# A change to a kernel

A Trainium2 kernel in raw Bass. Each change is traced through the code before it is run; then its result is given, and at the end why.

## The inputs

The reference program's inputs, by name, type and shape:

~~~text
x: float32 [2, 1024, 256]
ctx_1024: float32 [2, 77, 256]
fside_1x16xSxS2_0: float32 [1, 16, 1024, 77]
mask_BxS2_bk0: bool [2, 77]
g_xattn: float32 [4]
g_ffn: float32 [4]
L0_xattn_Wq: float32 [256, 256]
L0_xattn_bq: float32 [256]
L0_xattn_Wk: float32 [256, 256]
L0_xattn_bk: float32 [256]
L0_xattn_Wv: float32 [256, 256]
L0_xattn_bv: float32 [256]
L0_xattn_Wp: float32 [256, 256]
L0_xattn_bp: float32 [256]
L0_ffn_W_fc: float32 [1024, 256]
L0_ffn_b_fc: float32 [1024]
L0_ffn_A_fc: float32 [16, 256]
L0_ffn_B_fc: float32 [1024, 16]
L0_ffn_W_proj: float32 [256, 1024]
L0_ffn_b_proj: float32 [256]
L0_ffn_A_proj: float32 [16, 1024]
L0_ffn_B_proj: float32 [256, 16]
L1_xattn_W_a: float32 [256, 256]
L1_xattn_W_p: float32 [100, 256]
L1_xattn_V_p: float32 [1, 100]
L1_ffn_ln_g: float32 [256]
L1_ffn_ln_b: float32 [256]
L1_ffn_w_qkv_l: float32 [256, 1536]
L1_ffn_w_out_l: float32 [512, 256]
L1_ffn_null_q: float32 [256]
L1_ffn_rt_q: float32 [1, 256]
L1_ffn_rt_kv: float32 [1, 256]
L1_ffn_rms_g: float32 [256]
L1_ffn_w_q_h: float32 [256, 512]
L1_ffn_w_kv_h: float32 [256, 8, 128]
L1_ffn_null_kv: float32 [2, 8, 64]
L1_ffn_w_out_h: float32 [512, 256]
L2_xattn_w_sim: float32 [768]
L2_xattn_b_sim: float32 [1]
L2_xattn_W_qv: float32 [1024, 256]
L2_xattn_b_qv: float32 [256]
L2_ffn_wf: float32 [256, 256]
L2_ffn_uf: float32 [256, 256]
L2_ffn_bf: float32 [256]
L2_ffn_wi: float32 [256, 256]
L2_ffn_ui: float32 [256, 256]
L2_ffn_bi: float32 [256]
L2_ffn_wc: float32 [256, 256]
L2_ffn_uc: float32 [256, 256]
L2_ffn_bc: float32 [256]
L2_ffn_wo: float32 [256, 256]
L2_ffn_uo: float32 [256, 256]
L2_ffn_bo: float32 [256]
L2_ffn_in_c: float32 [256]
L3_xattn_q_w: float32 [256, 256]
L3_xattn_q_b: float32 [256]
L3_xattn_k_w: float32 [256, 256]
L3_xattn_k_b: float32 [256]
L3_xattn_v_w: float32 [256, 256]
L3_xattn_v_b: float32 [256]
L3_xattn_o_w: float32 [256, 256]
L3_xattn_o_b: float32 [256]
L3_ffn_gate_w: float32 [16, 256]
L3_ffn_w1: float32 [16, 256, 128]
L3_ffn_w3: float32 [16, 256, 128]
L3_ffn_w2: float32 [16, 128, 256]
~~~

## The kernel

This version passes the check below. Parts that the changes do not touch are left out, as marked.

~~~python
from contextlib import ExitStack
import numpy as np
import concourse.bass as bass
from concourse import mybir
F32 = mybir.dt.float32
BF16 = mybir.dt.bfloat16
U8 = mybir.dt.uint8
I32 = mybir.dt.int32
ALU = mybir.AluOpType
ACT = mybir.ActivationFunctionType
AX = mybir.AxisListType
P = 128
B, S, D = 2, 1024, 256
NT = B * S // P
HT = S // P
DC = D // P
# ... lines 17 to 21 left out
SK = {"A": SC + 1, "G": SC}
# ... lines 23 to 27 left out
HDH = H8 * DH
WINDOW = 64
HC = HDH // P
NQ, NKV = 256, 512
FETCH, SEQ_CAP = 9.0 / 8.0, 2048
NE, TOP, INTER = 16, 4, 128
# ... lines 34 to 52 left out
def columns(pack):
    at, out = 0, {}
# ... lines 55 to 60 left out
        self.eng, self.sem, self.base, self.k, self.i, self.per = eng, sem, 0, 0, None, 0
# ... lines 62 to 111 left out
def done(layer, name):
    total = 0
    for each, count in TOTALS[name].items():
        if each == layer:
            return total
        total += count
def build(nc, ins, out):
    ctx = ExitStack()
    with ctx:
        def sb(name, shape, dt=F32):
            return ctx.enter_context(nc.sbuf_tensor(name, shape, dt))
        sems = {}
        def sem(name):
            if name not in sems:
                sems[name] = ctx.enter_context(nc.semaphore(name))
            return sems[name]
# ... lines 128 to 131 left out
        mean = sb("mean", [P, NT, 1])
# ... lines 133 to 164 left out
        ps = ctx.enter_context(nc.psum_tensor("ps", [P, 8, 512], F32))
        ident = pk["const"]["ident"]
# ... lines 167 to 188 left out
        NVB, NCHUNK = len(VBLOCKS), 5
        SHIFT_AT = 162
        shifted = sb("shifted", [P, 420])
        KV = carve([("kbd", (DC, B, HPC * SC)), ("vflat", (NVB, B * DC, HB32)), ("vs", (B * DC, P))], hflat)
# ... lines 193 to 203 left out
        S_TILES, HPT = 4, 2
# ... lines 205 to 216 left out
        def s_psum(u):
            at = u % 2 * HPT * SC
# ... lines 219 to 251 left out
        def heads16_pe(pe, L):
# ... lines 253 to 270 left out
            def spread_values(part):
# ... lines 272 to 275 left out
                for k in range(NVB // 2):
                    r, g = VBLOCKS[part * NVB // 2 + k]
                    for j in range(2):
                        h = 2 * g + j
                        at = SHIFT_AT + r * P - h * SK[L]
# ... lines 281 to 284 left out
            def turn_x(n):
                if n == 1:
                    pe.wait_ge(s("xT_ready"), 1 + done(L, "xT_ready"))
                if n >= 2:
                    pe.wait_ge(s("pT_ready"), 2 * (2 * n - 4) + 1 + done(L, "pT_ready"))
                for b in range(B):
                    pe.wait_ge(s("xn_ready"), nth(n, B, b) + done(L, "xn_ready"))
                    for c in range(DC):
                        mm = nc.tensor.transpose(ps[:, XT_BANK, c * D + b * P:c * D + (b + 1) * P],
                                                 A["xn"][:, b, c * P:(c + 1) * P], ident)
                mm.then_inc(s("xT_ps"), 1)
            def queries(n, co):
                pe.wait_ge(s("xT_ready"), nth(n, 1, 0) + done(L, "xT_ready"))
# ... lines 298 to 307 left out
            def scores(g):
# ... lines 309 to 319 left out
                for c in range(DC):
                    at = c * HPT * SC
# ... lines 322 to 328 left out
            def turn_p(k, xs):
# ... lines 330 to 334 left out
                pe.wait_ge(s("xT_ready"), xs + done(L, "xT_ready"))
# ... lines 336 to 415 left out
        def heads16_act(act, L):
# ... lines 417 to 422 left out
            def normed(n):
                for b in range(B):
                    t = n + b * HT
                    nc.scalar.activation(A["xn"][:, b, :], x[:, t, :], ACT.Identity, bias=A["nm"][:, t, :],
                                         scale=rstd[:, t, :]).then_inc(s("xn_ready"), 1)
            def take_x(n):
                act.wait_ge(s("xT_ps"), nth(n, 1, 0) + done(L, "xT_ps"))
                nc.scalar.copy(A["xnT"], ps[:, XT_BANK, :].rearrange("p (c n) -> p c n", c=DC)).then_inc(s("xT_ready"), 1)
# ... lines 431 to 455 left out
            def take_spread(part):
                act.wait_ge(s("kv_ps"), 3 + part + done(L, "kv_ps"))
                half = KV["vflat"][:, part * NVB // 2:(part + 1) * NVB // 2].rearrange("p k m e -> p (k m e)")
                nc.scalar.copy(half, ps[:, (CTXV_BANK, CTXK_BANK)[part], :]).then_inc(s("vs_ready"), 1)
# ... lines 460 to 562 left out
        def heads16_dve(dve, L):
# ... lines 564 to 569 left out
            def normed(n):
                for b in range(B):
                    t = n + b * HT
                    ve.tensor_scalar(A["xn"][:, b, :], x[:, t, :], mean[:, t, :], rstd[:, t, :],
                                     ALU.subtract, ALU.mult).then_inc(s("xn_ready"), 1)
# ... lines 575 to 624 left out
            dve.wait_ge(s("xT_ps"), 1 + done(L, "xT_ps"))
# ... lines 626 to 633 left out
            for g in range(NG16 + 2):
# ... lines 635 to 645 left out
                if L == "A" and g == 1:
                    dve.wait_ge(s("xT_ps"), 2 + done(L, "xT_ps"))
# ... lines 648 to 670 left out
        def norm_var_dve(dve, tiles):
            link, ve = chain_dve.link, nc.vector
            m0, m1, v0, v1 = (by_batch(stats[:, :, k])[:, :, tiles] for k in (1, 4, 2, 5))
            half, t1 = (by_batch(small[:, a:a + NT])[:, :, tiles] for a in (256, 272))
# ... lines 675 to 686 left out
        def norm_dve(dve, L, tiles=WHOLE):
            norm_var_dve(dve, tiles)
            norm_std_dve(dve, L, tiles)
        def norm_act(act, L, tiles=WHOLE):
# ... lines 691 to 701 left out
        QCOLS = 512
        ABSMAX_ROW, ABSMAX_ALL = ps[0:2, 0, 320:320 + P], ps[:, 0, 320:322]
        def ffn_quant_pool(pool, q):
            gp, link = nc.gpsimd, chain_pool.link
            j, step = divmod(q, 4)
            k, at = j // 4, j % 4 * QCOLS
# ... lines 708 to 743 left out
        def ffn_pe(pe):
            w, lo = pk["B"], pk["lora"]
# ... lines 746 to 757 left out
            def turn_x(n):
                for b in range(B):
                    pe.wait_ge(sem("xn_ready"), nth(n, B, b) + done("B", "xn_ready"))
                    for c in range(DC):
                        mm = nc.tensor.transpose(ps[:, 0, c * D + b * P:c * D + (b + 1) * P],
                                                 BW["xn"][:, b, c * P:(c + 1) * P], ident)
                mm.then_inc(sem("xT_ps"), 1)
            def pair(n, more, first=False):
                pe.wait_ge(sem("xT_ready"), nth(n, 1, 0) + done("B", "xT_ready"))
# ... lines 767 to 784 left out
                    mm.then_inc(sem("y_ps"), 1)
# ... lines 786 to 790 left out
        def ffn_act(act):
            def take_x(n):
                act.wait_ge(sem("xT_ps"), nth(n, 1, 0) + done("B", "xT_ps"))
                nc.scalar.copy(BW["xnT"], ps[:, 0, :].rearrange("p (c n) -> p c n", c=DC)).then_inc(sem("xT_ready"), 1)
# ... lines 795 to 805 left out
        def ffn_dve(dve):
            def normed(n):
                for b in range(B):
                    t = n + b * HT
                    nc.vector.tensor_scalar(BW["xn"][:, b, :], x[:, t, :], mean[:, t, :], rstd[:, t, :],
                                            ALU.subtract, ALU.mult).then_inc(sem("xn_ready"), 1)
# ... lines 812 to 816 left out
                    dve.wait_ge(sem("y_ps"), nth(n, B, b) + done("B", "y_ps"))
# ... lines 818 to 831 left out
        def local_pe(pe):
# ... lines 833 to 845 left out
            def turn_x(n):
                for b in range(B):
                    pe.wait_ge(sem("xn_ready"), n * B + b + 1 + done("C", "xn_ready"))
                    for c in range(DC):
                        mm = nc.tensor.transpose(ps[:, n % 2, c * D + b * P:c * D + (b + 1) * P],
                                                 CW["xn"][:, n % 2, b, c * P:(c + 1) * P], ident)
                mm.then_inc(sem("xT_ps"), 1)
            def project_x(n):
                pe.wait_ge(sem("xT_ready"), n + 1 + done("C", "xT_ready"))
# ... lines 855 to 864 left out
                        mm = nc.tensor.matmul(ps[:, 3 + n % 2, b * SC:(b + 1) * SC], CW["xnT"][:, n % 2, c, b * P:(b + 1) * P],
                                              CW["keys"][:, c, b * SC:(b + 1) * SC], start=c == 0, stop=c == DC - 1)
# ... lines 867 to 883 left out
                                     start=True, stop=True).then_inc(sem("y_ps"), 1)
# ... lines 885 to 895 left out
        def local_act(act):
# ... lines 897 to 900 left out
            def take_x(n):
                act.wait_ge(sem("xT_ps"), n + 1 + done("C", "xT_ps"))
                nc.scalar.copy(CW["xnT"][:, n % 2], ps[:, n % 2, :].rearrange("p (c n) -> p c n", c=DC)).then_inc(sem("xT_ready"), 1)
# ... lines 904 to 923 left out
                    act.wait_ge(sem("y_ps"), 4 * (r + 1) + done("C", "y_ps"))
# ... lines 925 to 940 left out
        def local_dve(dve):
# ... lines 942 to 947 left out
            def normed(n):
                for b in range(B):
                    t = n + b * HT
                    ve.tensor_scalar(CW["xn"][:, n % 2, b, :], x[:, t, :], mean[:, t, :], rstd[:, t, :],
                                     ALU.subtract, ALU.mult).then_inc(sem("xn_ready"), 1)
# ... lines 953 to 989 left out
                        dve.wait_ge(sem("y_ps"), (2 * g + r) * 4 + k + B + done("C", "y_ps"))
# ... lines 991 to 998 left out
            for n in range(HT - 2):
                dve.wait_ge(sem("xT_ps"), n + 1 + done("C", "xT_ps"))
# ... lines 1001 to 1021 left out
        def sim_pe(pe):
# ... lines 1023 to 1035 left out
            def turn_x(n):
                if n >= 2:
                    pe.wait_ge(sem("xT_ready"), nth(n - 2, 1, 0) + done("E", "xT_ready"))
                for b in range(B):
                    pe.wait_ge(sem("xn_ready"), nth(n, B, b) + done("E", "xn_ready"))
                    for c in range(DC):
                        mm = nc.tensor.transpose(ps[:, n % 2, c * D + b * P:c * D + (b + 1) * P],
                                                 EW["xn"][:, n % 2, b, c * P:(c + 1) * P], ident)
                mm.then_inc(sem("xT_ps"), 1)
            def similarity(n):
                pe.wait_ge(sem("xT_ready"), nth(n, 1, 0) + done("E", "xT_ready"))
                for b in range(B):
                    at = (n % 2 * B + b) * SC
# ... lines 1049 to 1052 left out
            def turn_a(i):
                pe.wait_ge(sem("E_soft"), i // EHALF + 1)
                if i < 2:
                    pe.wait_ge(sem("xT_ready"), nth(HT - 2 + i, 1, 0) + done("E", "xT_ready"))
# ... lines 1057 to 1084 left out
                mm.then_inc(sem("y_ps"), 1)
# ... lines 1086 to 1146 left out
        def sim_act(act):
# ... lines 1148 to 1159 left out
            for n in range(HT):
                act.wait_ge(sem("xT_ps"), nth(n, 1, 0) + done("E", "xT_ps"))
                nc.scalar.copy(hflat[:, n * 4 * P:(n + 1) * 4 * P], ps[:, n % 2, :]).then_inc(sem("xT_ready"), 1)
# ... lines 1163 to 1180 left out
        def sim_dve(dve):
# ... lines 1182 to 1189 left out
            def normed(n):
                if n >= 2:
                    dve.wait_ge(sem("xT_ps"), nth(n - 2, 1, 0) + done("E", "xT_ps"))
                for b in range(B):
                    t = n + b * HT
                    ve.tensor_scalar(EW["xn"][:, n % 2, b, :], x[:, t, :], mean[:, t, :], rstd[:, t, :],
                                     ALU.subtract, ALU.mult).then_inc(sem("xn_ready"), 1)
            def half(v, h):
# ... lines 1198 to 1222 left out
                    dve.wait_ge(sem("y_ps"), nth(i, B, b) + done("E", "y_ps"))
# ... lines 1224 to 1246 left out
            link(ve.tensor_tensor(EW["wrm"], EW["wr"], by_t(mean), ALU.mult))
# ... lines 1248 to 1274 left out
        GW = carve([("xn", (FJ, B, D)), ("xnT", (2, DC, B, FJ * P)), ("gate", (B, 3, DC * FJ * P)), ("c1", (DC, FJ * P)), ("c2", (DC, FJ * P)),
                    ("t", (FJ, D)), ("y", (FJ, B, D)), ("bias", (2, 3 * DC)), ("c0", (DC,))])
        FY_BANK, FU_BANK, FU0_BANK = (7, 6), 0, 1
        def rnn_pe(pe):
# ... lines 1279 to 1288 left out
            def turn_x(s):
                for j in range(FJ):
                    n = s * FJ + j
                    if j == 0 and s >= 2:
                        pe.wait_ge(sem("F_ysum_ready"), (s - 1) * FJ)
                    if j:
                        pe.wait_ge(sem("xT_ready"), n + done("F", "xT_ready"))
                    for b in range(B):
                        pe.wait_ge(sem("xn_ready"), nth(n, B, b) + done("F", "xn_ready"))
                        for c in range(DC):
                            mm = nc.tensor.transpose(ps[:, 0, c * D + b * P:c * D + (b + 1) * P],
                                                     GW["xn"][:, j, b, c * P:(c + 1) * P], ident)
                    mm.then_inc(sem("xT_ps"), 1)
# ... lines 1302 to 1309 left out
            def from_x(s, b):
                for g in range(3):
# ... lines 1312 to 1319 left out
                    mm = gate_part(b, g, "w", GW["xnT"][:, s % 2, :, b])
# ... lines 1321 to 1326 left out
            def outputs(s):
                for j in range(FJ):
# ... lines 1329 to 1332 left out
                    for b in range(B):
                        for ci in range(DC):
                            nc.tensor.matmul(ps[:, FY_BANK[j], b * D:(b + 1) * D], GW["xnT"][:, s % 2, ci, b, j * P:(j + 1) * P],
                                             w["wo"][:, ci * D:(ci + 1) * D], start=ci == 0, stop=ci == DC - 1)
                pe.wait_ge(sem("F_c2_ready"), s + 1)
                if s + 1 < FS:
                    pe.wait_ge(sem("xT_ready"), (s + 2) * FJ + done("F", "xT_ready"))
# ... lines 1340 to 1343 left out
                mm.then_inc(sem("y_ps"), FJ)
            turn_x(0)
            pe.wait_ge(sem("xT_ready"), FJ + done("F", "xT_ready"))
            for s in range(FS):
# ... lines 1348 to 1351 left out
                if s + 1 < FS:
                    turn_x(s + 1)
                from_state(s)
                if s + 1 < FS:
                    pe.wait_ge(sem("xT_ready"), (s + 2) * FJ + done("F", "xT_ready"))
            outputs(FS - 1)
        def rnn_act(act):
            def take_x(s):
                for j in range(FJ):
                    act.wait_ge(sem("xT_ps"), s * FJ + j + 1 + done("F", "xT_ps"))
                    nc.scalar.copy(GW["xnT"][:, s % 2, :, :, j * P:(j + 1) * P],
                                   ps[:, 0, :].rearrange("p (c b n) -> p c b n", c=DC, b=B)).then_inc(sem("xT_ready"), 1)
# ... lines 1364 to 1376 left out
            take_x(0)
            for s in range(FS):
# ... lines 1379 to 1381 left out
                if s + 1 < FS:
                    take_x(s + 1)
                gates_of(s, 1)
            squash(FS - 1)
        def rnn_dve(dve):
# ... lines 1387 to 1398 left out
            def normed(s):
                if s:
                    dve.wait_ge(sem("xT_ps"), s * FJ + done("F", "xT_ps"))
                for j in range(FJ):
                    for b in range(B):
                        t = s * FJ + j + b * HT
                        ve.tensor_scalar(GW["xn"][:, j, b, :], x[:, t, :], mean[:, t, :], rstd[:, t, :],
                                         ALU.subtract, ALU.mult).then_inc(sem("xn_ready"), 1)
# ... lines 1407 to 1421 left out
                dve.wait_ge(sem("y_ps"), (s + 1) * FJ + done("F", "y_ps"))
# ... lines 1423 to 1433 left out
            normed(0)
            biases()
            normed(1)
            for s in range(FS):
                gated(s, 0)
                if s:
                    summed(s - 1)
                    if s + 1 < FS:
                        normed(s + 1)
# ... lines 1443 to 1447 left out
        NG = 2 * B
# ... lines 1449 to 1459 left out
        def over_t(v):
            return v.rearrange("p (g o) -> p g o", o=1).to_broadcast([P, NG, HT])
        SPAN = S + P
        LB = carve([("xnT", (DC, SPAN)), ("kT", (HC, SPAN)), ("v", (HT, HDH))], big)
# ... lines 1464 to 1469 stand in the diff
        negrow = small[0:1, 320:320 + WINDOW]
        DEV = small[:, 400:400 + 3 * NT].rearrange("p (k n) -> p k n", k=3)
        NSLOT = NKV + NQ
        HB = carve([("sel", (B, HT, NSLOT // 2)), ("xqT", (DC, NQ)), ("xkT", (DC, NKV)), ("kT", (HC, NKV)),
                    ("v", (NKV // P, HDH))], big)
        SEL16 = HB["sel"].bitcast(mybir.dt.float16)
        slots16 = sb("slots16", [P, NKV], mybir.dt.float16)[:, :]
        token16 = sb("token16", [P, NT, 2], mybir.dt.float16)
        tokens = sb("tokens", [P, B, 2, NQ // P])
        onek = sb("onek", [P, B, NKV // P])
        lane = sb("lane", [P, 1])[:, :]
        slot_idx = sb("slot_idx", [P, B, NSLOT // P], mybir.dt.uint32)
        ONE_STEP = 2.0 ** 24
        GATHERED = [hall[:, b * NSLOT // P:(b + 1) * NSLOT // P, :] for b in range(B)]
        HWK = carve([("qT", (HC, NQ)), ("selT", (2, S)), ("p", (2, 2, NKV)), ("pT", (2, 2 * NKV)), ("oT", (HC, P)), ("routed", (2, D)),
                     ("gnull", (D,)), ("A", (2, P)), ("nsn", (2, H8)), ("top", (2, 2)), ("nm", (2, 2)), ("dn", (2, 2)), ("sum", (2, 2)),
                     ("pn", (2, 2)), ("rs", (2, 2))])
        QC, KC = NQ // P, NKV // P
        ROUNDS, SPELL, CAP = 50, 7, 60.0
# ... lines 1489 to 1495 stand in the diff
        V_BANK = [1, 2, 3, 4, 0, 7, 5, 6]
        NV = HT
        X_AT = P // 2
        def light_dve(dve):
# ... lines 1500 to 1503 left out
            half, var, mean_ = small[:, 256:256 + NT], small[:, 272:272 + NT], mean[:, :, 0]
            link(ve.tensor_tensor(var, m0, m1, ALU.add))
            link(ve.tensor_scalar(mean_, var, 0.5, None, ALU.mult))
            link(ve.tensor_tensor(half, m0, m1, ALU.subtract))
            link(ve.scalar_tensor_tensor(out=half, in0=half, scalar=0.25, in1=half, op0=ALU.mult, op1=ALU.mult))
            link(ve.tensor_tensor(var, v0, v1, ALU.add))
            link(ve.scalar_tensor_tensor(out=var, in0=var, scalar=1.0 / D, in1=half, op0=ALU.mult, op1=ALU.add))
            link(ve.tensor_scalar(DEV[:, 0, :], var, EPS, None, ALU.add))
            link(ve.tensor_scalar(DEV[:, 1, :], var, 1.0 + EPS, EPS * EPS, ALU.mult, ALU.add))
            ve.tensor_scalar(DEV[:, 2, :], var, float(D), None, ALU.mult).then_inc(sem("var"), 1)
            dve.wait_ge(sem("std"), 1 + done("D", "std"))
            link(ve.reciprocal(DEV[:, 0:2, :], DEV[:, 0:2, :]))
            sT, eT, flow = LW["sT"][0:NR], LW["eT"][0:NR], RT["flow"][0:NR]
            group, turned, which = RT["group"][0:NR], RT["turned"][0:NR], RT["which"][0:NR]
            m, c, th, part, ln, kv = (RT["col"][0:NR, j:j + 1] for j in range(6))
            level = sT[:, P:P + 1]
            power, fraction = (SHARE_BITS[0:NR, j:j + 1] for j in range(2))
            keff = [min(k * FETCH, SEQ_CAP) for k in (NQ, NKV)]
# ... lines 1522 to 1528 stand in the diff
            def token_scores():
                for t in range(NT):
                    if t >= 2:
                        dve.wait_ge(sem("D_h_read"), 2 * (t - 1))
                    for k, rt in enumerate(("rtq", "rtkv")):
                        ve.scalar_tensor_tensor(out=LW["junk"][:, t % 2, k, :], in0=x[:, t, :], scalar=mean[:, t, :], in1=r[rt],
                                                op0=ALU.subtract, op1=ALU.mult,
                                                accum_out=s_cols[:, t + k * NT, :]).then_inc(sem("D_h_read"), 1)
            def row_scales():
                dve.wait_ge(sem("D_h_read"), 2 * NT)
                s = RT["s"].rearrange("p (k b) t -> p k (b t)", k=2)
                ve.tensor_tensor(s, s, DEV[:, 0:1, :].to_broadcast([P, 2, NT]), ALU.mult).then_inc(sem("D_h_read"), 1)
                norm = RT["ssq"]
                link(ve.tensor_tensor(norm, DEV[:, 2, :], DEV[:, 0, :], ALU.mult))
                link(ve.tensor_scalar(norm, norm, 1e-12, None, ALU.max))
                link(ve.reciprocal(norm, norm))
                link(ve.tensor_tensor(norm, norm, DEV[:, 0, :], ALU.mult))
# ... lines 1546 to 1552 left out
            def route_setup():
                level0 = [float(np.log(np.float32(S)) - np.log(np.float32(k))) for k in keff]
                for rr, k in enumerate((NQ, NKV)):
                    link(ve.memset(RT["k"][:, rr * B:(rr + 1) * B], float(k)))
                link(ve.tensor_reduce(which, ident[0:NR, 0:NR].rearrange("p (g t) -> p g t", g=NG), AX.X, ALU.add))
                wide = which.rearrange("p (g o) -> p g o", o=1).to_broadcast([NR, NG, HT])
                half = group.rearrange("p (g t) -> p g t", g=NG)
                for rr in range(2):
                    link(ve.tensor_scalar(half[:, rr * B:(rr + 1) * B], wide[:, rr * B:(rr + 1) * B], 1.0 / keff[rr], None, ALU.mult))
# ... lines 1562 to 1605 left out
            def take_v(b):
                for j in range(NV):
                    dve.wait_ge(sem("D_v_ps"), nth(b, NV, j))
                    ve.tensor_copy(LB["v"][:, j, :], ps[:, V_BANK[j], :]).then_inc(sem("D_v_ready"), 1)
                    if j == 3:
                        heads = lambda p0, lo: ps[p0:p0 + WINDOW, 1:5, :].rearrange("p k (h n) -> p (k h) n", h=2)[:, :, lo:lo + WINDOW]
# ... lines 1612 to 1615 left out
            def row_max(n, u):
                dve.wait_ge(sem("s_ps"), nth(n, 2, u) + done("D", "s_ps"))
                ve.tensor_reduce(LW["nm"][:, u, :], ps[:, 1 + 2 * u:3 + 2 * u, :].rearrange("p k (h s) -> p (k h) s", h=2),
                                 AX.X, ALU.max, negate=True).then_inc(sem("D_nm_ready"), 1)
            def weigh_sum(n, u):
                dve.wait_ge(sem("p_ready"), nth(n, 2, u) + done("D", "p_ready"))
                ve.reciprocal(LW["rs"][:, u, :], LW["sum"][:, u, :]).then_inc(sem("rs_ready"), 1)
            def update(n):
                dve.wait_ge(sem("D_scaled"), n + 1)
# ... lines 1625 to 1630 stand in the diff
                elif i % 2 == 0:
                    if slot == 0:
                        spell_start(i // 2)
                    else:
                        rounds(i // 2 * SPELL, 2)
                else:
# ... lines 1637 to 1645 stand in the diff
                if i:
                    update(n - 1)
                if more:
# ... lines 1649 to 1659 stand in the diff
                else:
                    for i in range(HT // 2, SPELLS):
                        spell_start(i)
                        rounds(i * SPELL, SPELL)
# ... lines 1664 to 1668 left out
                    dve.wait_ge(sem("D_sc_taken"), 1)
                    selected_ones()
                row_max(b * HT, 0)
                row_max(b * HT, 1)
# ... lines 1673 to 1678 stand in the diff
            eT, sT = LW["eT"][0:NR], LW["sT"][0:NR]
            th, ln = (RT["col"][0:NR, j:j + 1] for j in (2, 4))
            def route_exp(i):
                act.wait_ge(sem("D_y_shift"), i + 1)
# ... lines 1683 to 1686 left out
            def take_x(n):
                act.wait_ge(sem("xT_ps"), n + 1 + done("D", "xT_ps"))
                spans = [(0, P, X_AT + n % HT * P)]
                if n % HT == 0:
# ... lines 1691 to 1697 stand in the diff
                act.wait_ge(sem("D_k_ps"), nth(b, NQK, g))
                bank = QK_BANK[g % len(QK_BANK)]
                if g < len(QGROUPS):
                    c, half = QGROUPS[g]
                    a = nc.scalar.activation(LW["qT"][:, c, half * 512:(half + 1) * 512], ps[:, bank, :], ACT.Copy, scale=DH ** -0.5)
                else:
                    c, half = KGROUPS[g - len(QGROUPS)]
                    a = nc.scalar.copy(LB["kT"][:, c, X_AT + half * 512:X_AT + (half + 1) * 512], ps[:, bank, :])
                a.then_inc(sem("D_k_ready"), 1)
            def take_pT(n, u):
                act.wait_ge(sem("pT_ps"), nth(n, 2, u) + done("D", "pT_ps"))
                nc.scalar.copy(LW["pT"][:, u, :].rearrange("p (k n) -> p k n", k=2), ps[:, 5:7, :]).then_inc(sem("pT_ready"), 1)
            def exps(n, u):
                act.wait_ge(sem("D_nm_ready"), nth(n, 2, u))
                for h in range(4):
                    a = nc.scalar.activation(LW["p"][:, u, h, :], ps[:, 1 + 2 * u + h % 2, h // 2 * D:(h // 2 + 1) * D],
                                             ACT.Exp, bias=LW["nm"][:, u, h % 2 * 2 + h // 2:h % 2 * 2 + h // 2 + 1],
                                             accum_out=LW["sum"][:, u, h:h + 1])
                a.then_inc(sem("p_ready"), 1)
            def take_o(n, u):
                act.wait_ge(sem("o_ps"), nth(n, 2, u) + done("D", "o_ps"))
                nc.scalar.copy(LW["oT"][:, 2 * u:2 * u + 2, :].rearrange("p c n -> p (c n)"),
                               ps[:, 7, u * D:(u + 1) * D]).then_inc(sem("on_ready"), 1)
            def tile(b, i):
                n, more = b * HT + i, i + 1 < HT
# ... lines 1723 to 1728 left out
                if more:
                    exps(n + 1, 0)
                if b == 0 and i % 2 == 0:
                    route_exp(i // 2)
                take_pT(n, 1)
                if not more:
                    take_o(n, 0)
                    take_o(n, 1)
# ... lines 1737 to 1746 stand in the diff
                        else:
                            route_ln()
                            act.wait_ge(sem("D_y_shift"), SPELLS + 1)
                            nc.scalar.activation(eT[:, 0:P], eT[:, 0:P], ACT.Exp).then_inc(sem("D_sc"), 1)
# ... lines 1751 to 1753 left out
        def light_pool(pool):
            def share(n, u):
                pool.wait_ge(sem("rs_ready"), nth(n, 2, u) + done("D", "rs_ready"))
                for half in range(2):
                    heads = slice(2 * half, 2 * half + 2)
                    nc.gpsimd.tensor_tensor(LW["p"][:, u, heads, :], LW["p"][:, u, heads, :],
                                            LW["rs"][:, u, heads].rearrange("p (h o) -> p h o", o=1).to_broadcast([P, 2, 2 * P]),
                                            ALU.mult).then_inc(sem("pn_ready"), 1)
            for n in range(NT):
                share(n, 0)
                share(n, 1)
        def light_pe(pe):
            w = pk["D"]
# ... lines 1767 to 1782 stand in the diff
                if g < len(QGROUPS):
                    (c, half), col = QGROUPS[g], 0
                else:
                    (c, half), col = KGROUPS[g - len(QGROUPS)], HDH
                at, col = X_AT + half * 512, col + c * P
                for ci in range(DC):
                    mm = nc.tensor.matmul(ps[:, bank, :], w["wqkv"][:, ci * 3 * HDH + col:ci * 3 * HDH + col + P],
                                          LB["xnT"][:, ci, at:at + 512], start=ci == 0, stop=ci == DC - 1)
                mm.then_inc(sem("D_k_ps"), 1)
            def project_v(b, j):
# ... lines 1793 to 1796 left out
                at = j * P if j else S
                for ci in range(DC):
                    mm = nc.tensor.matmul(ps[:, V_BANK[j], :], LB["xnT"][:, ci, at:at + P],
                                          w["wqkv"][:, ci * 3 * HDH + 2 * HDH:(ci + 1) * 3 * HDH], start=ci == 0, stop=ci == DC - 1)
                mm.then_inc(sem("D_v_ps"), 1)
            def scores(b, i, u):
                n = b * HT + i
                for pos in range(2):
# ... lines 1805 to 1808 left out
                    for wnd in range(2):
                        lo, hi = wnd * WINDOW, wnd * WINDOW + 3 * WINDOW
                        if i == 0 and wnd == 0:
                            lo += WINDOW
                        if i == HT - 1 and wnd == 1:
                            hi -= WINDOW
                        for k in range(2):
                            hd, half = 4 * u + 2 * pos + k, slice(k * DH, (k + 1) * DH)
                            mm = nc.tensor.matmul(ps[wnd * WINDOW:(wnd + 1) * WINDOW, 1 + 2 * u + k, pos * D + lo:pos * D + hi],
                                                  LW["qT"][half, hd // 2, i * P + wnd * WINDOW:i * P + (wnd + 1) * WINDOW],
                                                  LB["kT"][half, hd // 2, i * P + lo:i * P + hi], start=True, stop=True,
                                                  skip_group_check=True)
                mm.then_inc(sem("s_ps"), 1)
            def turn_p(n, u):
                if n or u:
                    pe.wait_ge(sem("pT_ready"), nth(n, 2, u) - 1 + done("D", "pT_ready"))
                for h in range(4):
                    if h % 2 == 0:
                        pe.wait_ge(sem("pn_ready"), nth(n, 4, 2 * u + h // 2) + done("D", "pn_ready"))
                    for k in range(2):
                        m = 2 * h + k
                        mm = nc.tensor.transpose(ps[:, 5 + m // 4, m % 4 * P:(m % 4 + 1) * P],
                                                 LW["p"][:, u, h, k * P:(k + 1) * P], ident)
                mm.then_inc(sem("pT_ps"), 1)
            def weigh_v(n, i, u):
# ... lines 1834 to 1836 left out
                for pair in range(2):
                    for k in range(2):
                        for j in range(2):
                            h = 2 * pair + j
                            hd = 4 * u + h
                            mm = nc.tensor.matmul(ps[j * DH:(j + 1) * DH, 7, u * D + pair * P:u * D + (pair + 1) * P],
                                                  LB["v"][:, (i + k) % HT, hd * DH:(hd + 1) * DH],
                                                  LW["pT"][:, u, (2 * h + k) * P:(2 * h + k + 1) * P], start=k == 0, stop=k == 1,
                                                  skip_group_check=True)
                mm.then_inc(sem("o_ps"), 1)
# ... lines 1847 to 1852 stand in the diff
                    mm = nc.tensor.matmul(ps[:, 0, 0:D], LW["oT"][:, c, :], w["wout"][:, c * D:(c + 1) * D],
                                          start=c == 0, stop=c == HC - 1)
                mm.then_inc(sem("y_ps"), 1)
            def tile(b, i):
                n, more = b * HT + i, i + 1 < HT
                turn_p(n, 0)
                if more:
                    scores(b, i + 1, 0)
                if i:
                    weigh_v(n - 1, i - 1, 1)
                    project(n - 1)
                turn_p(n, 1)
# ... lines 1865 to 1875 stand in the diff
                for j in range(NV):
                    project_v(b, j)
                pe.wait_ge(sem("D_blocked"), b + 1)
                scores(b, 0, 0)
                scores(b, 0, 1)
                pe.wait_ge(sem("D_v_ready"), nth(b, NV, NV - 1))
                if b == 1:
                    pe.wait_ge(sem("D_sc"), 1)
                    nc.tensor.transpose(ps[:, 5, 0:NR], LW["eT"][0:NR, 0:P], ident[0:NR, 0:NR]).then_inc(sem("D_sT_ps"), 1)
# ... lines 1885 to 1926 left out
        def route_pool(pool):
# ... lines 1928 to 1930 left out
            for n in range(NT):
                gp.tensor_scalar(hall[:, n, :], x[:, n, :], mean[:, n, :], RT["scale"][:, n:n + 1], ALU.subtract, ALU.mult
# ... lines 1933 to 1947 left out
        def route_sp(sp):
            sp.wait_ge(sem("D_sc"), 1)
            sp.dma_start(score_rows, LW["eT"][0:NR, 0:P]).then_inc(sem("rows_out"), 16)
# ... lines 1951 to 1957 left out
        HUNITS = [(qc, c) for qc in range(QC) for c in range(HC)]
# ... lines 1959 to 1961 left out
        def heavy_dve(dve):
# ... lines 1963 to 1966 left out
            def onehot(b, t):
                for k, lo, hi in ((1, 0, NKV), (0, NKV, NSLOT)):
                    ve.tensor_scalar(SEL16[:, b, t, lo:hi], slots16[:, 0:hi - lo], pos_cols[:, b * HT + t + k * NT, :], None,
                                     ALU.is_equal).then_inc(sem("D_onehot"), 1)
            def take_columns(b):
# ... lines 1972 to 1975 left out
                for h in range(2):
                    ve.tensor_scalar(tokens[:, b, h, :], pairs[:, KC:, 0], -float(b * S + h * 512), None, ALU.add).then_inc(sem("D_slots"), 1)
# ... lines 1978 to 1980 left out
            def take_v(b):
                for k, bank in VH_BANK.items():
                    dve.wait_ge(sem("D_vh_ps"), b * KC + list(VH_BANK).index(k) + 1)
# ... lines 1984 to 2056 left out
        def heavy_act(act):
# ... lines 2058 to 2068 left out
            def take_k(b, c):
                act.wait_ge(sem("D_kh_ps"), nth(b, HC, c))
# ... lines 2071 to 2092 left out
            for b in range(B):
                for c in range(1, HC):
# ... lines 2095 to 2110 left out
        def heavy_pe(pe):
# ... lines 2112 to 2152 left out
            def project_v(b, k):
                if k >= 2:
                    pe.wait_ge(sem("D_kh"), nth(b, HC, KH_BANK.index(VH_BANK[k])))
# ... lines 2156 to 2168 left out
            def scores(b, u):
                qc, c = HUNITS[u]
                for j in range(2):
                    half = slice(j * DH, (j + 1) * DH)
# ... lines 2173 to 2204 left out
            def project_out(b, qc):
                pe.wait_ge(sem("D_oh"), b * NHU + (qc + 1) * HC)
# ... lines 2207 to 2265 left out
        MW = carve([("pr", (NT, NE)), ("gt", (NT, NE)), ("eq", (NT, NE)), ("cum", (NT, NE)), ("mcs", (NT, NE)), ("nm", (NT,)),
# ... lines 2267 to 2289 left out
        FIRST_T = NT // 2
        NJT = (B * S * TOP + NE * (P - 1)) // P
# ... lines 2292 to 2302 left out
        def gate_turn(pe, n):
            pe.wait_ge(sem("x_new"), B * (n + 1) + done("G", "x_new"))
            if n >= 3:
                pe.wait_ge(sem("xT_ready"), nth(n - 3, 1, 0) + done("H", "xT_ready"))
# ... lines 2307 to 2310 left out
            mm.then_inc(sem("xT_ps"), 1)
# ... lines 2312 to 2315 left out
        def gate_logits(pe, n):
            pe.wait_ge(sem("xT_ready"), nth(n, 1, 0) + done("H", "xT_ready"))
# ... lines 2318 to 2323 left out
        def gate_copy(act, n):
            act.wait_ge(sem("xT_ps"), nth(n, 1, 0) + done("H", "xT_ps"))
            nc.scalar.copy(XT_ALL[:, n, :], ps[:, n % 3, :]).then_inc(sem("xT_ready"), 1)
        FETCH_AHEAD = NJ1 + 23
        IN_LOOP = {NJ1 + at + k: (t, k) for t, at in enumerate((14, 20, 25)) for k in range(TOP)}
        def moe_pe(pe):
# ... lines 2330 to 2345 left out
            for t in range(NT):
# ... lines 2347 to 2352 left out
                if t == NHOT:
                    pe.wait_ge(sem("H_step"), 4)
                    nc.tensor.transpose(EJ_ROW, MW["ej"], ident).then_inc(sem("H_table_ps"), 1)
# ... lines 2356 to 2372 left out
            def turn_act(j):
# ... lines 2374 to 2376 left out
                nc.tensor.transpose(ps[:, AT_B[j % 2], 0:P], MW["act"][:, j % 2, :], ident).then_inc(sem("H_aT_ps"), 1)
# ... lines 2378 to 2392 left out
            at = {0: expert(0)}
# ... lines 2394 to 2432 left out
        def moe_dve(dve):
# ... lines 2434 to 2476 left out
            half = lambda v: v.rearrange("p (o e) -> p o e", o=1).to_broadcast([P, NT - FIRST_T, NE])
# ... lines 2478 to 2494 left out
            u4, hi = MW["u8"][:, :, 0:TOP], MW["hi"]
# ... lines 2496 to 2587 left out
        def moe_pool(pool):
# ... lines 2589 to 2601 left out
            def back(t, k):
                tiles = 2 * ((NJ1 + 1) // 2) if t < FIRST_T else NJT
# ... lines 2604 to 2643 left out
        def _(sp):
            def load_x(tiles, name):
                for b in range(B):
                    sp.dma_start(x[:, b * HT + tiles.start:b * HT + tiles.stop, :],
                                 ins["x"][b, tiles.start * P:tiles.stop * P, :].rearrange("(t p) d -> p t d", p=P)).then_inc(sem(name), 16)
# ... lines 2649 to 2656 left out
            def load_bands():
                src, at = ins["pack_lora"], 0
                for name, whole, step in (("afc", D, lambda j: j // 2), ("bfcT", F0, lambda j: j % 2),
                                          ("aproj", F0, lambda j: j), ("bprojT", D, lambda j: 0)):
                    n = pk["lora"][name].shape[1]
                    for j in range(4):
                        sp.dma_start(pk["lora"][name][j * HB32:j * HB32 + RANK, :],
                                     src[:, at + step(j) * n:at + (step(j) + 1) * n]).then_inc(sem("B_in"), 16)
# ... lines 2665 to 2734 left out
        def _(dve):
# ... lines 2736 to 2751 left out
            dve.wait_ge(sem("D_x_light"), NT)
# ... lines 2753 to 2767 left out
def kernel(**inputs):
# ... lines 2769 to 2828 left out
    ins = {k[3:]: nc.dram_tensor(k, a.shape, mybir.dt.from_np(a.dtype), kind="ExternalInput").ap()
# ... lines 2830 to 2833 left out
~~~

## The check

Each version is built for the chip and then run in the instruction-level simulator with its race detector on. The run must end, and the outputs must be finite and agree with the reference within bounds. A version can fail by a data race, a semaphore race, a deadlock, NaN or inf, wrong values, a read of memory that it has not written, or a refusal by the build. The simulator fills memory that was never written with NaN and refuses most reads of bytes that still belong to an earlier tile.

## Change 1, to the kernel above

~~~diff
--- before.py
+++ after.py
@@ -1464,6 +1464,10 @@
         LW = carve([("qT", (HC, S)), ("p", (2, 4, 2 * P)), ("pT", (2, 8 * P)), ("oT", (HC, P)), ("nm", (2, 4)), ("sum", (2, 4)),
                     ("rs", (2, 4)), ("sT", (P + 1,)), ("eT", (P + 1,))])
         LW["xn"] = LW["oT"].rearrange("p (j c) n -> p j (c n)", j=2)
+        xn_next = sb("xn_next", [P, 2, D])
+        light_xn = lambda n: LW["xn"][:, n % 2, :] if n < HT else xn_next[:, n % 2, :]
+        light_xT_ps = lambda n: ps[:, 5 + n % 2 if n < HT else 0, 0:DC * P]
+        light_spans = lambda n: [(0, X_AT, X_AT + S)][n % HT:1] + [(0, P, X_AT + n % HT * P)]
         LW["junk"] = LW["p"].rearrange("p (j c) h n -> p j c (h n)", c=1)[:, :, 0, 0:2 * D].rearrange("p j (k n) -> p j k n", k=2)
         RROW = [big[:, 0:S], big[:, S:2 * S], dpack[:, 0:S], dpack[:, S:2 * S]]
         RJUNK = dpack[:, 2 * S:3 * S]
@@ -1489,7 +1493,7 @@
         SPELLS = (ROUNDS - 1) // SPELL
         LN2 = float(np.log(2.0))
         SHARE_BITS = small[:, 460:462].bitcast(I32)
-        QGROUPS = [(c, half) for c in range(HC) for half in range(2)]
+        QGROUPS = [(c, half) for half in range(2) for c in range(HC)]
         KGROUPS = QGROUPS
         NQK = len(QGROUPS) + len(KGROUPS)
         QK_BANK = [1, 2, 3, 4, 7, 0]
@@ -1522,7 +1526,7 @@
             def normed(n):
                 if n % HT >= 2:
                     dve.wait_ge(sem("xT_ps"), n - 1 + done("D", "xT_ps"))
-                ve.tensor_scalar(LW["xn"][:, n % 2, :], x[:, n, :], mean[:, n, :], DEV[:, 1, n:n + 1],
+                ve.tensor_scalar(light_xn(n), x[:, n, :], mean[:, n, :], DEV[:, 1, n:n + 1],
                                  ALU.subtract, ALU.mult).then_inc(sem("xn_ready"), 1)
             def blocked_row():
                 link(ve.memset(negrow, NEG))
@@ -1625,6 +1629,13 @@
                 dve.wait_ge(sem("y_ps"), nth(n, 1, 0) + done("D", "y_ps"))
                 ve.scalar_tensor_tensor(out=x[:, n, :], in0=ps[:, 0, 0:D], scalar=gates[:, 5:6], in1=x[:, n, :],
                                         op0=ALU.mult, op1=ALU.add).then_inc(sem("D_x_light"), 1)
+            def take_next(n):
+                dve.wait_ge(sem("xT_ps"), HT + n + 1 + done("D", "xT_ps"))
+                for lo, hi, at in light_spans(HT + n):
+                    for c in range(DC):
+                        a = ve.tensor_scalar(LB["xnT"][:, c, at:at + hi - lo], light_xT_ps(HT + n)[:, c * P + lo:c * P + hi],
+                                             w["lng"][:, c:c + 1], w["lnb"][:, c:c + 1], ALU.mult, ALU.add)
+                a.then_inc(sem("xT_ready"), 1)
             def between(b, i, slot):
                 if b:
                     ranks(4 * i + 2 * slot, 2)
@@ -1637,9 +1648,13 @@
                     rounds(i // 2 * SPELL + (2 if slot == 0 else 5), 3 if slot == 0 else 2)
             def tile(b, i):
                 n, more = b * HT + i, i + 1 < HT
+                if b == 0 and i:
+                    take_next(n - 1)
                 weigh_sum(n, 1)
                 if more:
                     row_max(n + 1, 0)
+                if b == 0:
+                    normed(HT + i)
                 between(b, i, 0)
                 if more:
                     weigh_sum(n + 1, 0)
@@ -1649,11 +1664,11 @@
                     row_max(n + 1, 1)
                 between(b, i, 1)
             for b in range(B):
-                for i in range(HT):
-                    normed(b * HT + i)
-                    if b == 0 and i == 1:
-                        blocked_row()
                 if b == 0:
+                    for i in range(HT):
+                        normed(i)
+                        if i == 1:
+                            blocked_row()
                     token_scores()
                     row_scales()
                     route_setup()
@@ -1673,6 +1688,8 @@
                 weigh_sum(b * HT, 0)
                 for i in range(HT):
                     tile(b, i)
+                if b == 0:
+                    take_next(HT - 1)
                 update(b * HT + HT - 1)
         def light_act(act):
             w = pk["D"]
@@ -1691,7 +1708,7 @@
                     spans = [(0, X_AT, X_AT + S)] + spans
                 for lo, hi, at in spans:
                     for c in range(DC):
-                        a = nc.scalar.activation(LB["xnT"][:, c, at:at + hi - lo], ps[:, 5 + n % 2, c * P + lo:c * P + hi],
+                        a = nc.scalar.activation(LB["xnT"][:, c, at:at + hi - lo], light_xT_ps(n)[:, c * P + lo:c * P + hi],
                                                  ACT.Identity, scale=w["lng"][:, c:c + 1], bias=w["lnb"][:, c:c + 1])
                 a.then_inc(sem("xT_ready"), 1)
             def take_qk(b, g):
@@ -1737,10 +1754,13 @@
             act.wait_ge(sem("var"), 1 + done("D", "var"))
             nc.scalar.activation(DEV, DEV, ACT.Sqrt).then_inc(sem("std"), 1)
             for b in range(B):
-                for i in range(HT):
-                    take_x(b * HT + i)
+                if b == 0:
+                    for i in range(HT // 2):
+                        take_x(i)
                 for g in range(NQK):
                     take_qk(b, g)
+                    if b == 0 and g < HT // 2:
+                        take_x(HT // 2 + g)
                     if b == 1 and g % 4 == 1:
                         if HT // 2 + g // 4 < SPELLS:
                             route_exp(HT // 2 + g // 4)
@@ -1767,16 +1787,19 @@
             pe.wait_ge(sem("D_in"), LOADS["D"])
             def turn_x(n):
                 pe.wait_ge(sem("xn_ready"), n + 1 + done("D", "xn_ready"))
-                if n % HT >= 2:
+                if 2 <= n < HT:
                     pe.wait_ge(sem("xT_ready"), n - 1 + done("D", "xT_ready"))
+                if n > HT:
+                    pe.wait_ge(sem("D_x_light"), n - HT)
                 for c in range(DC):
-                    mm = nc.tensor.transpose(ps[:, 5 + n % 2, c * P:(c + 1) * P], LW["xn"][:, n % 2, c * P:(c + 1) * P], ident)
+                    mm = nc.tensor.transpose(light_xT_ps(n)[:, c * P:(c + 1) * P], light_xn(n)[:, c * P:(c + 1) * P], ident)
                 mm.then_inc(sem("xT_ps"), 1)
             def project_qk(b, g):
-                if g == 0:
-                    pe.wait_ge(sem("xT_ready"), b * HT + HT + done("D", "xT_ready"))
-                    if b:
-                        pe.wait_ge(sem("D_x_light"), b * HT)
+                if g in (0, HC):
+                    tiles = HT // 2 if b == 0 and g == 0 else b * HT + HT
+                    pe.wait_ge(sem("xT_ready"), tiles + done("D", "xT_ready"))
+                if b and g == QK_BANK.index(0):
+                    pe.wait_ge(sem("D_x_light"), b * HT)
                 if g >= len(QK_BANK):
                     pe.wait_ge(sem("D_k_ready"), nth(b, NQK, g - len(QK_BANK)))
                 bank = QK_BANK[g % len(QK_BANK)]
@@ -1847,6 +1870,8 @@
             def project(n):
                 if n:
                     pe.wait_ge(sem("D_x_light"), n)
+                if n < HT:
+                    pe.wait_ge(sem("xT_ready"), HT + n + 1 + done("D", "xT_ready"))
                 for c in range(HC):
                     if c % 2 == 0:
                         pe.wait_ge(sem("on_ready"), nth(n, 2, c // 2) + done("D", "on_ready"))
@@ -1865,11 +1890,16 @@
                 if more:
                     scores(b, i + 1, 1)
                 weigh_v(n, i, 0)
+                if b == 0:
+                    turn_x(HT + i)
             for b in range(B):
-                for i in range(HT):
-                    turn_x(b * HT + i)
+                if b == 0:
+                    for i in range(HT // 2):
+                        turn_x(i)
                 for g in range(NQK):
                     project_qk(b, g)
+                    if b == 0 and g < HT // 2:
+                        turn_x(HT // 2 + g)
                 if b == 0:
                     pe.wait_ge(sem("D_h_read"), 2 * NT + 1)
                     nc.tensor.transpose(ps[0:NR, 5, 0:P], flat32(RT["s"]), ident).then_inc(sem("D_sT_ps"), 1)
~~~

### Trace

1. The diff, in order.
- Carve area: new SBUF tensor `xn_next` [128, 2, 256]; `light_xn`, `light_xT_ps` (banks 5/6 for n<8, bank 0 for n>=8) and `light_spans`.
- `QGROUPS` becomes half-major.
- DVE `normed` writes `light_xn(n)`. New `take_next` reads bank 0, writes `LB["xnT"]` and increments `xT_ready`. `tile` gains `take_next(n - 1)` and `normed(HT + i)`; the batch loop norms only tiles 0..7; `take_next(7)` comes before `update(7)`.
- ACT: `take_x` uses `light_xT_ps`. Only batch 0 calls it, four times before the groups and four between them.
- PE: `turn_x` gets new waits and operands, `project_qk` waits at g 0, 4 and 5, `project` waits on `xT_ready`, and `turn_x(HT + i)` ends each batch-0 tile.

2. Constants: HT=8, NT=16, HC=4 (HDH = 8 heads of 64, matching four `oT` chunks), NQK=16, X_AT=64. `xn_next` costs 2·256·4 = 2048 B per partition, small growth; the total cannot be formed. `5 + n % 2 if n < HT else 0` parses as (5+n%2) or 0. `[(0, 64, 1088)][n % HT:1]` gives one wrap span for n%8=0 and none otherwise, the same spans as `take_x`.

3. Does the half-major order read unwritten `xnT`? Groups 0..3 use half 0, columns 64..576. Tiles 0..3 fill 64..576 exactly, and g=0 waits for `xT_ready` 4. Groups 4..7 use 576..1088, tiles 4..7, and g=4 waits for 8. K groups come later. Producer and consumer index the same lists, so each c/half lands in its own place.

4. Could `scores(0,0,0)` read a K half not yet copied, given that lines 1805-1808 of `scores` are left out? `project_v` reuses banks 1,2,3,4, last filled by groups 12..15 (g%6 = 0..3). Bank 4 can only be reused after group 15's copy. The bank wait is also in left-out lines, but the banks follow g, which the reorder does not touch. `D_v_ready` for all eight V tiles is awaited after the scores. Nothing printed shows a gap.

5. Interleave in batch 0. PE: turns 0..3, qk0, turn4, qk1, turn5, qk2, turn6, qk3, turn7, qk4. ACT: takes 0..3, qk0, take4, ..., qk3, take7. turn4 waits for `xT_ready` 3, turn7 for 6 (take5, after qk1's copy). qk4 waits for 8, and take7 follows qk3's copy, which PE has issued. DVE `normed(7)` waits for `xT_ps` 6, turn5. No cycle. Banks 5/6 alternate against 1,2,3,4, so no clash.

6. Batch-1 normalisation slots. `normed(8+i)` writes `xn_next` slot i%2. At i=2, n=10, it waits for `xT_ps` 9, meaning turn8 has read slot 0. At i=7 it waits for 14, turn13 on slot 1. i=0,1 use fresh slots. PE `turn_x(8+i)` waits for `xn_ready` 9+i. x tiles 8..15 are not updated before batch 1, and `DEV[:,1]` was read even later in the old code.

7. Bank 0 carries Q/K groups 5 and 11, V tile 4, the transposes and y. Who read bank 0 last? `take_v(0)` on DVE, and PE has waited for `D_v_ready` of all eight. turn9 waits for `D_x_light` 1, so `update(0)` has read y. turn15 waits for 7, `update(6)`. In the other direction, `project(0)` waits for `xT_ready` 9 = `take_next(0)`, and `project(7)` waits for 16. DVE's own two reads are on one engine. Every PE write is fenced from the DVE reads, which the Trainium skill's PSUM page asks for by bank and quadrant.

8. Does that ring deadlock? PE tile i: turn_p(i,0), scores(i+1,0), weigh_v(i-1,1), project(i-1), turn_p(i,1), scores(i+1,1), weigh_v(i,0), turn_x(8+i). DVE tile i: take_next(i-1), weigh_sum(i,1), row_max(i+1,0), normed(8+i), rounds, weigh_sum(i+1,0), update(i-1), row_max(i+1,1).
- i=0: turn8 needs normed(8), which needs scores(1,0), earlier on PE.
- i=3: take_next(2) needs turn10 (end of PE tile 2), which needs `D_x_light` 2, update(1) in DVE tile 2. project(2) then needs take_next(2), and update(2) needs project(2). turn11 needs update(2), and DVE reaches it through ACT `exps(4,0)`, which itself waits only for DVE work already passed.
- i=7: take_next(6), project(6), update(6), turn15, take_next(7), project(7), update(7). It terminates.

9. `LB["xnT"]` is overwritten during batch 0's tiles. `take_next(0)` waits for `xT_ps` 9, and turn8 follows all `project_v(0, j)` on PE. The Trainium skill's TensorE page says matmuls start and complete in program order, so the old reads are finished. `RROW` also lies in `big`, but `ranks` runs only for batch 1 and its DMA waits for `D_sc`, incremented in batch 1.

10. `take_next` reads `lng`/`lnb` on DVE. Is the load ordered? PE waits for `D_in` first of all, and `xT_ps` 9 follows it, so the order passes through. The name `w` in `light_dve` is not on a printed line; 1500-1503 are left out. Operands are one PSUM input, two [P,1] scalars and an SBUF output, legal for VectorE.

11. `xT_ready` now has two producers. ACT gives 1..8, DVE 9..16. DVE's first follows turn8, which follows PE's wait for 8. So no wait can be met by a mixed set, and the total stays 16, as `done` expects. Only the last op of `take_next` increments; the PSUM page gives VectorE's queue as strict FIFO.

12. Removed waits in batch 1. g=0 no longer waits for `D_x_light` 8. Banks 1..4: `turn_p(7,1)` waits for `pn_ready`, which follows `exps(7,1)` and the `row_max` calls. Bank 7 at g=4: `project(7)` waits for both `on_ready`. Bank 0 is at `QK_BANK.index(0)` = 5, where the wait for 8 now stands. Banks 5/6 last held pT; the weighing of V in tile 7 consumes the `pT_ready` data before `project_v(1, 6)`. `xT_ready` 16 is still awaited at g=0.

13. Forecast: no fault found. The riskiest new access is the transpose of tile 8+i into bank 0 beside y; `pe.wait_ge(sem("D_x_light"), n - HT)` and the new `xT_ready` wait in `project` close it. What remains is the left-out definition of `w`, the unseen waits and the 2 KiB of space.

Verdict before the run: it passes the check (chance of passing: 87 in 100).

### Result

The version passed the check. It also gave the right result on a Trainium2 chip.

## Why change 1 passed

A near version failed with a data race:

~~~text
PsumBankConflict: PSUM bank conflict (core 0): DVE READ(ps) and the earlier PE WRITE(ps) both use PSUM bank 0, partitions 0-31, and nothing orders them: the earlier instruction is PE instruction #1257 and engine DVE is only synchronized with PE instructions through #1255.
Prior Instruction I-4746 :  PE Matmult out=[dt.float32@ps_set+384:[[4096, 128], [1, 128]]] in=[dt.float32@pack_const_set:[[904, 128], [1, 128]], dt.float32@xn_next_set+384:[[512, 128], [1, 128]]] start_tensor_calc=True stop_tensor_calc=True is_transpose=True tile_size=(128, 128) tile_position=(0, 0)  update:S[xT_ps]++1
[cut]
~~~

From that version to this one (the hunks that bear on the fault; one other is left out):

~~~diff
--- before.py
+++ after.py
@@ -1467,5 +1467,6 @@
         xn_next = sb("xn_next", [P, 2, D])
         light_xn = lambda n: LW["xn"][:, n % 2, :] if n < HT else xn_next[:, n % 2, :]
-        light_xT_ps = lambda n: ps[:, 5 + n % 2, 0:DC * P] if n < HT else ps[:, 0, D:D + DC * P]
+        light_xT_ps = lambda n: ps[:, 5 + n % 2 if n < HT else 0, 0:DC * P]
+        light_spans = lambda n: [(0, X_AT, X_AT + S)][n % HT:1] + [(0, P, X_AT + n % HT * P)]
         LW["junk"] = LW["p"].rearrange("p (j c) h n -> p j c (h n)", c=1)[:, :, 0, 0:2 * D].rearrange("p j (k n) -> p j k n", k=2)
         RROW = [big[:, 0:S], big[:, S:2 * S], dpack[:, 0:S], dpack[:, S:2 * S]]
@@ -1629,4 +1630,11 @@
                 ve.scalar_tensor_tensor(out=x[:, n, :], in0=ps[:, 0, 0:D], scalar=gates[:, 5:6], in1=x[:, n, :],
                                         op0=ALU.mult, op1=ALU.add).then_inc(sem("D_x_light"), 1)
+            def take_next(n):
+                dve.wait_ge(sem("xT_ps"), HT + n + 1 + done("D", "xT_ps"))
+                for lo, hi, at in light_spans(HT + n):
+                    for c in range(DC):
+                        a = ve.tensor_scalar(LB["xnT"][:, c, at:at + hi - lo], light_xT_ps(HT + n)[:, c * P + lo:c * P + hi],
+                                             w["lng"][:, c:c + 1], w["lnb"][:, c:c + 1], ALU.mult, ALU.add)
+                a.then_inc(sem("xT_ready"), 1)
             def between(b, i, slot):
                 if b:
@@ -1641,4 +1649,6 @@
             def tile(b, i):
                 n, more = b * HT + i, i + 1 < HT
+                if b == 0 and i:
+                    take_next(n - 1)
                 weigh_sum(n, 1)
                 if more:
@@ -1679,4 +1689,6 @@
                 for i in range(HT):
                     tile(b, i)
+                if b == 0:
+                    take_next(HT - 1)
                 update(b * HT + HT - 1)
         def light_act(act):
@@ -1779,6 +1788,8 @@
             def turn_x(n):
                 pe.wait_ge(sem("xn_ready"), n + 1 + done("D", "xn_ready"))
-                if n % HT >= 2 or n > HT:
-                    pe.wait_ge(sem("xT_ready"), (n - 1 if n < HT else n) + done("D", "xT_ready"))
+                if 2 <= n < HT:
+                    pe.wait_ge(sem("xT_ready"), n - 1 + done("D", "xT_ready"))
+                if n > HT:
+                    pe.wait_ge(sem("D_x_light"), n - HT)
                 for c in range(DC):
                     mm = nc.tensor.transpose(light_xT_ps(n)[:, c * P:(c + 1) * P], light_xn(n)[:, c * P:(c + 1) * P], ident)
@@ -1860,4 +1871,6 @@
                 if n:
                     pe.wait_ge(sem("D_x_light"), n)
+                if n < HT:
+                    pe.wait_ge(sem("xT_ready"), HT + n + 1 + done("D", "xT_ready"))
                 for c in range(HC):
                     if c % 2 == 0:
@@ -1874,10 +1887,10 @@
                     weigh_v(n - 1, i - 1, 1)
                     project(n - 1)
-                if b == 0:
-                    turn_x(HT + i)
                 turn_p(n, 1)
                 if more:
                     scores(b, i + 1, 1)
                 weigh_v(n, i, 0)
+                if b == 0:
+                    turn_x(HT + i)
             for b in range(B):
                 if b == 0:
~~~

The change moves batch 1's transposes into batch 0's tile loop and puts them in PSUM bank 0, where `project` writes y and DVE's `update` reads it. Only a fence in each direction keeps that legal. Before a transpose, `pe.wait_ge(sem("D_x_light"), n - HT)` makes PE wait until `update` of the previous tile has read y. Before `project(n)`, `pe.wait_ge(sem("xT_ready"), HT + n + 1 + done("D", "xT_ready"))` makes it wait until `take_next(n)` has read the transpose.

The near version used bank 0 too, at columns `D:D + DC * P`, beside y. Its `turn_x` waited only for `xn_ready` and `xT_ready`, so nothing made it wait for DVE's read of y. The message names a PE transpose from `xn_next` into `ps` and a DVE READ of bank 0 synchronized only through PE #1255. The DVE read is `update`'s `in0=ps[:, 0, 0:D]`: the two transposes of `turn_x` are #1256 and #1257, and #1255 is the last matmul of the `project` before them, whose `y_ps` `update` waits for. No other bank-0 read by DVE is printed in that loop. Disjoint columns did not help. The rule, in the message and the PSUM page, is that two engines conflict by bank and quadrant, not by address. Here y and the transpose even share columns, and the two waits, with DVE's own waits on `xT_ps` and `y_ps`, order every pair.

The trace in hindsight. The forecast was right. Step 7 decided it, with step 8 showing that the two fences form no cycle. Step 12 is loose: "the weighing of V in tile 7 consumes the `pT_ready` data before `project_v(1, 6)`" holds, since `weigh_v(7, 7, 1)` must feed `o_ps` before the last `project`; the waits of `weigh_v` are on left-out lines. Steps 4, 10 and 12 rested on left-out lines: the waits of `project_v` and `weigh_v`, and the name `w` in `light_dve`. The pass settles for the simulator that `w` resolves, the space suffices and those waits order the accesses; the chip run gave the right result.

To carry over. When a transpose is moved into a PSUM bank that another stage's result shares, check for a wait in each direction between the PE write and the other engine's read, even where the columns are disjoint.
